# A change to a kernel

A Trainium2 kernel in Tile for eight cores. Each change is traced through the code before it is run; then its result is given, and at the end why.

## The inputs

From the reference program:

~~~python
kernel_name = 'mk_seq_preln_d1_jaxref_r8_c82277'
_drawn_inputs = setup_float32
def setup_float32(seed: int=0):
    np.random.seed(seed)
    _w = jnp.asarray
    def _L0_attn_setup():
        import jax, jax.numpy as jnp
        import numpy as np
        D_ATT_IN = 128
        NUM_HEADS = 16
        D_Q = 64
        D_V = 64
        D_MODEL = 128
        def _trunc_normal(key, shape, std):
            return jax.random.truncated_normal(key, -3.0, 3.0, shape, dtype=jnp.float32) * std
        key = jax.random.key(0)
        k_x, k_q, k_k, k_v, k_o = jax.random.split(key, 5)
        def init_w(k, out_f, in_f):
            s = np.sqrt(2.0 / (in_f + out_f))
            return _trunc_normal(k, (out_f, in_f), s)
        return {'in_features': jax.random.normal(k_x, (4, 256, D_ATT_IN), dtype=jnp.float32), 'w_q': init_w(k_q, NUM_HEADS * D_Q, D_ATT_IN), 'w_k': init_w(k_k, NUM_HEADS * D_Q, D_ATT_IN), 'w_v': init_w(k_v, NUM_HEADS * D_V, D_ATT_IN), 'w_o': init_w(k_o, D_MODEL, NUM_HEADS * D_V)}
    _L0_attn_in = _L0_attn_setup()
    def _L0_ffn_setup():
        import jax, jax.numpy as jnp
        import numpy as np
        E, K, D, H = (8, 2, 128, 256)
        B, S = (1, 128)
        def _grouped_swiglu(x_sorted, counts, w1, w2, w3):
            if hasattr(jax.lax, 'ragged_dot'):
                gs = counts.astype(jnp.int32)
                h = jax.nn.silu(jax.lax.ragged_dot(x_sorted, w1, gs)) * jax.lax.ragged_dot(x_sorted, w3, gs)
                return jax.lax.ragged_dot(h, w2, gs)
            pos = jnp.arange(x_sorted.shape[0])
            eid = jnp.searchsorted(jnp.cumsum(counts), pos, side='right')
            out = jnp.zeros((x_sorted.shape[0], w2.shape[-1]), x_sorted.dtype)
            for e in range(w1.shape[0]):
                xm = jnp.where((eid == e)[:, None], x_sorted, 0.0)
                he = jax.nn.silu(xm @ w1[e]) * (xm @ w3[e])
                out = out + he @ w2[e]
            return out
        key = jax.random.key(0)
        k0, k1, k2, k3, k4 = jax.random.split(key, 5)
        sD = 1.0 / np.sqrt(D)
        sH = 1.0 / np.sqrt(H)
        return {'hidden_states': jax.random.normal(k0, (B, S, D), jnp.float32), 'gate_w': jax.random.normal(k1, (E, D), jnp.float32) * sD, 'w1': jax.random.normal(k2, (E, D, H), jnp.float32) * sD, 'w2': jax.random.normal(k3, (E, H, D), jnp.float32) * sH, 'w3': jax.random.normal(k4, (E, D, H), jnp.float32) * sD}
    _L0_ffn_in = _L0_ffn_setup()
    _d = {'L0_attn_in_features': _L0_attn_in['in_features'], 'L0_attn_w_q': _L0_attn_in['w_q'], 'L0_attn_w_k': _L0_attn_in['w_k'], 'L0_attn_w_v': _L0_attn_in['w_v'], 'L0_attn_w_o': _L0_attn_in['w_o'], 'L0_ffn_gate_w': _L0_ffn_in['gate_w'], 'L0_ffn_w1': _L0_ffn_in['w1'], 'L0_ffn_w2': _L0_ffn_in['w2'], 'L0_ffn_w3': _L0_ffn_in['w3']}
    _x0 = _d['L0_attn_in_features']
    _d['L0_attn_in_features'] = jax.random.normal(jax.random.fold_in(jax.random.key(0), 1), (4, 1024, 128), dtype=_x0.dtype)
    del _x0
    return _d
def setup_float32(seed=0):
    import zlib
    import numpy as np
    out = dict(_drawn_inputs(seed))
    spreads = {}
    factors = {}
    for name, (base, spread) in spreads.items():
        noise = np.random.default_rng([zlib.crc32(name.encode()), seed]).standard_normal(out[name].shape)
        drawn = base * np.exp(spread * noise) if base else spread * noise
        out[name] = jnp.asarray(drawn.astype(out[name].dtype))
    for name, factor in factors.items():
        out[name] = (out[name] * factor).astype(out[name].dtype)
    return out
def setup_inputs():
    return {k: jnp.asarray(v).astype(jnp.bfloat16) for k, v in setup_float32(0).items()}
~~~

## The kernel

This version passes the check below. Lines that stand in the diff are not repeated here, as marked.

~~~python
from contextlib import ExitStack
import concourse.bass as bass
from concourse import mybir
F32 = mybir.dt.float32
BF16 = mybir.dt.bfloat16
# ... lines 6 to 12 stand in the diff
    nc = tc.nc
    x = ins["L0_attn_in_features"]
    wq, wk, wv, wo = (ins["L0_attn_w_" + c] for c in "qkvo")
# ... lines 16 to 179 stand in the diff
                        start=False,
# ... lines 181 to 337 stand in the diff
~~~

## The check

Each version is built for the chip and then run in the instruction-level simulator with its race detector on. The run must end, and the outputs must be finite and agree with the reference within bounds. A version can fail by a data race, a semaphore race, a deadlock, NaN or inf, wrong values, a read of memory that it has not written, or a refusal by the build. The simulator fills memory that was never written with NaN and refuses most reads of bytes that still belong to an earlier tile. Tile gives a tile its slot at its first write; tiles of one tag take their slots in the order in which the code first writes them, while other ready work may be reordered; a deadlock over slots is found when the kernel is built.

## Change 1, to the kernel above

~~~diff
--- before.py
+++ after.py
@@ -6,7 +6,9 @@
 AF = mybir.ActivationFunctionType
 OP = mybir.AluOpType
 AX = mybir.AxisListType
+ET = mybir.EngineType
 NEG = -1e30
+WARM = 10
 def input_shard_spec():
     return {"L0_attn_in_features": (("core_a", "core_b"), None, None)}
 def kernel(tc, ins, outs):
@@ -16,164 +18,181 @@
     gw, w1, w2, w3 = (ins["L0_ffn_" + c] for c in ("gate_w", "w1", "w2", "w3"))
     out = outs[0]
     act = nc.scalar.activation
+    mm = nc.tensor.matmul
     with ExitStack() as es:
         cp = es.enter_context(tc.sbuf_pool(name="const", bufs=1))
         wp = es.enter_context(tc.sbuf_pool(name="work", bufs=3))
-        nc.scalar.preload_act_table_set("natural_log_exp_and_others")
-        xall = cp.tile([128, 8, 128], BF16, name="xall")
-        xr = x[0].rearrange("(j p) d -> p j d", p=128)
+        dp = es.enter_context(tc.tile_pool(name="dram", bufs=1, space=bass.MemoryType.DRAM))
+        psM = es.enter_context(tc.psum_pool(name="psM", bufs=1))
+        psO = es.enter_context(tc.psum_pool(name="psO", bufs=1))
+        xall = cp.tile([128, 4, 2, 128], BF16, name="xall")
+        xr = x[0].rearrange("(t p r) d -> p t r d", t=4, r=2)
         wqs = cp.tile([128, 8, 128], BF16, name="wqs")
         wks = cp.tile([128, 8, 128], BF16, name="wks")
         wvs = cp.tile([128, 8, 128], BF16, name="wvs")
         wos = cp.tile([128, 128, 8], BF16, name="wos")
-        xq = cp.tile([128, 4, 128], BF16, name="xq")
-        gws = cp.tile([8, 128], BF16, name="gws")
+        gws = cp.tile([128, 128], BF16, name="gws")
         w1s = cp.tile([128, 8, 128, 2], BF16, name="w1s")
         w3s = cp.tile([128, 8, 128, 2], BF16, name="w3s")
         w2s = cp.tile([128, 8, 2, 128], BF16, name="w2s")
-        nc.sync.dma_start(out=xall[:, 0:4], in_=xr[:, 0:4])
-        nc.scalar.dma_start(out=xall[:, 4:8], in_=xr[:, 4:8])
-        nc.sync.dma_start(out=wks[:], in_=wk.rearrange("(p c) i -> p c i", c=8))
-        nc.scalar.dma_start(out=wqs[:], in_=wq.rearrange("(p c) i -> p c i", c=8))
-        nc.sync.dma_start(out=wos[:], in_=wo.rearrange("m (p c) -> m p c", c=8))
-        nc.sync.dma_start(out=wvs[:], in_=wv.rearrange("(p c) i -> p c i", c=8))
-        nc.sync.dma_start(out=gws[:], in_=gw[:, :])
-        h_sp = nc.sync.partition_id() % 2
-        nc.sync.dma_start(
-            out=xq[:],
-            in_=x[0].rearrange("(t p hh) d -> hh p t d", t=4, hh=2)[bass.ds(h_sp, 1)].rearrange("a p t d -> (a p) t d"),
-        )
-        nc.sync.dma_start(out=w1s[:], in_=w1.rearrange("e d (p c) -> d e p c", c=2))
-        nc.sync.dma_start(out=w3s[:], in_=w3.rearrange("e d (p c) -> d e p c", c=2))
-        nc.sync.dma_start(out=w2s[:], in_=w2.rearrange("e (p c) d -> p e c d", c=2))
-        ident = cp.tile([128, 128], BF16, name="ident")
-        nc.gpsimd.memset(ident[:], 0.0)
-        nc.gpsimd.affine_select(
-            out=ident[:], in_=ident[:], compare_op=OP.not_equal, fill=1.0, base=0, pattern=[[-1, 128]], channel_multiplier=1
-        )
-        eps = cp.tile([128, 1], F32, name="eps")
-        nc.vector.memset(eps[:], 1e-5)
-        V = cp.tile([128, 8, 132], BF16, name="V")
-        nc.vector.memset(V[:, :, 128:129], 1.0)
-        h_pe = nc.tensor.partition_id() % 2
-        h_pl = nc.gpsimd.partition_id() % 2
-        mw = cp.tile([128, 257], BF16, name="mw")
-        nc.gpsimd.memset(mw[:], 0.0)
-        nc.gpsimd.affine_select(
-            out=mw[:], in_=mw[:], compare_op=OP.is_ge, fill=NEG, base=1, pattern=[[-1, 257]], channel_multiplier=2
-        )
-        maskS = cp.tile([128, 256], BF16, name="maskS")
-        nc.gpsimd.tensor_copy(maskS[:], mw[:, bass.ds(1 - h_pl, 256)])
-        mt = cp.tile([128, 192, 2], BF16, name="mt")
-        nc.gpsimd.memset(mt[:], 0.0)
-        mtf = mt[:].rearrange("k z two -> k (z two)")
-        nc.gpsimd.affine_select(
-            out=mtf, in_=mtf, compare_op=OP.is_ge, fill=NEG, base=-128, pattern=[[1, 384]], channel_multiplier=-1
-        )
-        maskT = cp.tile([128, 2, 128], BF16, name="maskT")
-        for kb in range(2):
-            nc.gpsimd.tensor_copy(
-                maskT[:, kb], mt[:, 64 * (1 - kb) : 64 * (1 - kb) + 128, bass.ds(h_pl, 1)].rearrange("k z a -> k (z a)")
-            )
+        xq = cp.tile([128, 4, 128], BF16, name="xq")
         xn = cp.tile([128, 8, 128], BF16, name="xn")
-        xnT = cp.tile([128, 1024], BF16, name="xnT")
+        xnT = cp.tile([128, 8, 128], BF16, name="xnT")
         A = cp.tile([128, 128], BF16, name="A")
         B = cp.tile([128, 128], BF16, name="B")
         woT = cp.tile([128, 8, 128], BF16, name="woT")
         gwT = cp.tile([128, 8], BF16, name="gwT")
         QT = cp.tile([128, 4, 128], BF16, name="QT")
-        def ln_stats(src, n):
-            st = wp.tile([128, n, 6], F32, name="st%d" % n)
-            mv = wp.tile([128, n, 2], F32, name="mv%d" % n)
-            ls = wp.tile([128, n], F32, name="ls%d" % n)
-            rs = wp.tile([128, n], F32, name="rs%d" % n)
-            nm = wp.tile([128, n], F32, name="nm%d" % n)
-            for j in range(n):
-                nc.vector.bn_stats(out=st[:, j], in_=src(j))
-                nc.vector.bn_aggr(out=mv[:, j], in_=st[:, j])
-            act(ls[:], mv[:, :, 1], AF.Ln, bias=eps[:])
-            act(rs[:], ls[:], AF.Exp, scale=-0.5)
-            nc.vector.scalar_tensor_tensor(nm[:], mv[:, :, 0], -1.0, rs[:], OP.mult, OP.mult)
-            return mv, rs, nm
-        def apply_v(dst, src, st, j):
-            mv, rs, nm = st
-            nc.vector.tensor_scalar(dst, src, rs[:, j : j + 1], nm[:, j : j + 1], OP.mult, OP.add)
-        def apply_s(dst, src, st, j):
-            mv, rs, nm = st
-            act(dst, src, AF.Identity, scale=rs[:, j : j + 1], bias=nm[:, j : j + 1])
-        with tc.psum_pool(name="ps0", bufs=1) as ps0:
-            a_ps = ps0.tile([128, 128], F32, name="a_ps")
-            for hf in range(2):
-                st = ln_stats(lambda j: xall[:, 4 * hf + j], 4)
-                for j in range(4):
-                    (apply_v if j < 2 else apply_s)(xn[:, 4 * hf + j], xall[:, 4 * hf + j], st, j)
-                t_ps = ps0.tile([128, 4, 128], BF16, name="t_ps%d" % hf)
-                for j in range(4):
-                    nc.tensor.transpose(t_ps[:, j], xn[:, 4 * hf + j], ident[:])
-                if hf == 0:
-                    for c in range(8):
-                        nc.tensor.matmul(a_ps[:], wqs[:, c], wks[:, c], start=c == 0, stop=c == 7)
-                    nc.scalar.mul(A[:], a_ps[:], 1.0 / 32.0)
-                    nc.vector.tensor_copy(xnT[:, 0:512], t_ps[:].rearrange("p j q -> p (j q)"))
+        V = cp.tile([128, 8, 132], BF16, name="V")
+        eps = cp.tile([128, 1], F32, name="eps")
+        zero = cp.tile([128, 512], BF16, name="zero")
+        ident = cp.tile([128, 128], BF16, name="ident")
+        maskS = cp.tile([128, 2, 128], BF16, name="maskS")
+        maskT = cp.tile([128, 2, 128], BF16, name="maskT")
+        x1 = cp.tile([128, 4, 128], F32, name="x1")
+        xn2T = cp.tile([128, 4, 128], BF16, name="xn2T")
+        wrp = [cp.tile([128, 128], BF16, name="wrp%d" % i) for i in range(2)]
+        every = cp.tile([128, 4, 8, 128], BF16, name="every")
+        def ln_stats(blocks, key):
+            n = len(blocks)
+            st = cp.tile([128, n, 6], F32, name="st" + key)
+            mv = cp.tile([128, n, 2], F32, name="mv" + key)
+            ls = cp.tile([128, n], F32, name="ls" + key)
+            rs = cp.tile([128, n], F32, name="rs" + key)
+            nm = cp.tile([128, n], F32, name="nm" + key)
+            def stats(i):
+                nc.vector.bn_stats(out=st[:, i], in_=blocks[i])
+                nc.vector.bn_aggr(out=mv[:, i], in_=st[:, i])
+            def rstd():
+                act(ls[:], mv[:, :, 1], AF.Ln, bias=eps[:])
+                act(rs[:], ls[:], AF.Exp, scale=-0.5)
+            def shift():
+                nc.vector.scalar_tensor_tensor(nm[:], mv[:, :, 0], -1.0, rs[:], OP.mult, OP.mult)
+            def apply(eng, dst, i):
+                sc, b = rs[:, i : i + 1], nm[:, i : i + 1]
+                if eng == "a":
+                    act(dst, blocks[i], AF.Identity, scale=sc, bias=b)
                 else:
-                    nc.scalar.copy(xnT[:, 512:1024], t_ps[:].rearrange("p j q -> p (j q)"))
-                q_ps = ps0.tile([128, 2, 128], F32, name="q_ps%d" % hf)
-                nc.tensor.matmul(
-                    q_ps[:].rearrange("d t q -> d (t q)"),
+                    e = nc.vector if eng == "v" else nc.gpsimd
+                    e.tensor_scalar(dst, blocks[i], sc, b, OP.mult, OP.add)
+            return stats, rstd, shift, apply
+        nc.scalar.preload_act_table_set("natural_log_exp_and_others")
+        nc.sync.dma_start(out=xall[:, 0:2], in_=xr[:, 0:2])
+        nc.scalar.dma_start(out=xall[:, 2:4], in_=xr[:, 2:4])
+        nc.sync.dma_start(out=wks[:], in_=wk.rearrange("(p c) i -> p c i", c=8))
+        nc.scalar.dma_start(out=wqs[:], in_=wq.rearrange("(p c) i -> p c i", c=8))
+        nc.sync.dma_start(out=wos[:], in_=wo.rearrange("m (p c) -> m p c", c=8))
+        nc.sync.dma_start(out=wvs[:], in_=wv.rearrange("(p c) i -> p c i", c=8))
+        nc.vector.memset(zero[:], 0.0)
+        nc.vector.memset(eps[:], 1e-5)
+        nc.vector.memset(V[:, :, 128:129], 1.0)
+        nc.vector.memset(gws[:], 0.0)
+        for i in range(2):
+            nc.vector.memset(wrp[i][:], 0.0)
+        nc.sync.dma_start(out=gws[0:8, :], in_=gw[:, :])
+        nc.sync.dma_start(out=w1s[:], in_=w1.rearrange("e d (p c) -> d e p c", c=2))
+        nc.sync.dma_start(out=w3s[:], in_=w3.rearrange("e d (p c) -> d e p c", c=2))
+        nc.sync.dma_start(out=w2s[:], in_=w2.rearrange("e (p c) d -> p e c d", c=2))
+        nc.gpsimd.memset(ident[:], 0.0)
+        nc.gpsimd.affine_select(
+            out=ident[:], in_=ident[:], compare_op=OP.not_equal, fill=1.0, base=0, pattern=[[-1, 128]], channel_multiplier=1
+        )
+        h_pl = nc.gpsimd.partition_id() % 2
+        mwS = cp.tile([128, 129], BF16, name="mwS")
+        mwT = cp.tile([128, 129], BF16, name="mwT")
+        nc.gpsimd.memset(mwS[:], 0.0)
+        nc.gpsimd.affine_select(
+            out=mwS[:], in_=mwS[:], compare_op=OP.is_ge, fill=NEG, base=0, pattern=[[-1, 129]], channel_multiplier=1
+        )
+        nc.gpsimd.memset(mwT[:], 0.0)
+        nc.gpsimd.affine_select(
+            out=mwT[:], in_=mwT[:], compare_op=OP.is_ge, fill=NEG, base=-1, pattern=[[1, 129]], channel_multiplier=-1
+        )
+        nc.gpsimd.tensor_copy(maskS[:, 0], mwS[:, 0:128])
+        nc.gpsimd.tensor_copy(maskS[:, 1], mwS[:, bass.ds(1 - h_pl, 128)])
+        nc.gpsimd.tensor_copy(maskT[:, 0], mwT[:, 1:129])
+        nc.gpsimd.tensor_copy(maskT[:, 1], mwT[:, bass.ds(h_pl, 128)])
+        h_pe = nc.tensor.partition_id() % 2
+        xblk = [xall[:, j // 2, j % 2] for j in range(8)]
+        L0 = ln_stats(xblk[0:4], "a")
+        L1 = ln_stats(xblk[4:8], "b")
+        with tc.manual_schedule(engines={ET.PE, ET.Activation, ET.DVE}):
+            ps0 = es.enter_context(ExitStack())
+            p0p = ps0.enter_context(tc.psum_pool(name="ps0", bufs=1))
+            a_ps = p0p.tile([128, 128], F32, name="a_ps")
+            t0_ps = p0p.tile([128, 4, 128], BF16, name="t0_ps")
+            t1_ps = p0p.tile([128, 4, 128], BF16, name="t1_ps")
+            q1_ps = p0p.tile([128, 2, 128], F32, name="q1_ps")
+            q0_ps = p0p.tile([128, 2, 128], F32, name="q0_ps")
+            warm = p0p.tile([128, 512], F32, name="warm")
+            for i in range(WARM):
+                mm(warm[:], zero[:, 0:128], zero[:], start=True, stop=True)
+            for i in range(4):
+                L0[0](i)
+            L0[1]()
+            L1[0](0)
+            L1[0](1)
+            L0[2]()
+            L0[3]("v", xn[:, 0], 0)
+            L0[3]("a", xn[:, 2], 2)
+            L0[3]("p", xn[:, 3], 3)
+            L0[3]("v", xn[:, 1], 1)
+            for c in range(8):
+                mm(a_ps[:], wqs[:, c], wks[:, c], start=c == 0, stop=c == 7)
+            nc.scalar.mul(A[:], a_ps[:], 1.0 / 32.0)
+            for j in (0, 1, 2, 3):
+                nc.tensor.transpose(t0_ps[:, j], xn[:, j], ident[:])
+            L1[0](2)
+            L1[0](3)
+            nc.scalar.copy(xnT[:, 0:4], t0_ps[:])
+            def q_proj(q_ps, hf):
+                mm(
+                    q_ps[:],
                     A[:],
-                    xnT[:, 512 * hf : 512 * hf + 512]
-                    .rearrange("d (q hh) -> d q hh", hh=2)[:, :, bass.ds(h_pe, 1)]
-                    .rearrange("d q a -> d (q a)"),
+                    xnT[:, 4 * hf : 4 * hf + 4]
+                    .rearrange("d (t r) q -> d t r q", r=2)[:, :, bass.ds(h_pe, 1), :]
+                    .rearrange("d t a q -> d t (a q)"),
                     start=True,
                     stop=True,
                 )
-                nc.scalar.copy(QT[:, 2 * hf : 2 * hf + 2], q_ps[:])
-        x1 = cp.tile([128, 4, 128], F32, name="x1")
-        xn2T = cp.tile([128, 4, 128], BF16, name="xn2T")
-        wr = cp.tile([128, 4, 8], BF16, name="wr")
-        with tc.psum_pool(name="psS", bufs=2, reuse_waits="tile") as psS, tc.psum_pool(
-            name="psT", bufs=1, reuse_waits="tile"
-        ) as psT, tc.psum_pool(name="psO", bufs=1, reuse_waits="tile") as psO:
-            def scores(t):
+            q_proj(q0_ps, 0)
+            L1[1]()
+            L1[2]()
+            nc.scalar.copy(QT[:, 0:2], q0_ps[:])
+            L1[3]("v", xn[:, 4], 0)
+            L1[3]("p", xn[:, 6], 2)
+            L1[3]("v", xn[:, 5], 1)
+            L1[3]("p", xn[:, 7], 3)
+            nc.gpsimd.tensor_copy(xq[:], xall[:, :, bass.ds(h_pl, 1), :].rearrange("p t a d -> p t (a d)"))
+            ps0.close()
+            psA = es.enter_context(ExitStack())
+            psS = psA.enter_context(tc.psum_pool(name="psS", bufs=2, reuse_waits="tile"))
+            psT = psA.enter_context(tc.psum_pool(name="psT", bufs=1, reuse_waits="tile"))
+            def scores(s_ps, t):
                 nk = 2 * t + 2
-                s_ps = psS.tile([128, 1024], F32, name="s_ps")
                 for b in range(0, nk, 4):
                     n = min(4, nk - b)
                     last = b + n == nk
-                    nc.tensor.matmul(
-                        s_ps[:, b * 128 : (b + n) * 128],
-                        QT[:, t],
-                        xnT[:, b * 128 : (b + n) * 128],
-                        start=True,
-                        stop=not last,
-                    )
+                    mm(s_ps[:, b : b + n], QT[:, t], xnT[:, b : b + n], start=True, stop=not last)
                     if last:
-                        nc.tensor.matmul(
-                            s_ps[:, nk * 128 - 256 : nk * 128], ident[:], maskS[:], start=False, stop=True
-                        )
-                negm = wp.tile([128, 1], BF16, name="negm")
-                nc.vector.tensor_reduce(negm[:], s_ps[:, 0 : nk * 128], AX.X, OP.max, negate=True)
+                        mm(s_ps[:, nk - 2 : nk], ident[:], maskS[:], start=False, stop=True)
+            def rowmax(s_ps, t):
+                negm = cp.tile([128, 1], BF16, name="negm%d" % t)
+                nc.vector.tensor_reduce(
+                    negm[:], s_ps[:, 0 : 2 * t + 2].rearrange("q j k -> q (j k)"), AX.X, OP.max, negate=True
+                )
                 return negm
-            def probs(t, negm):
+            def scores_t(st_ps, t):
                 nk = 2 * t + 2
-                st_ps = psT.tile([128, 8, 128], F32, name="st_ps")
+                for b in range(0, nk, 4):
+                    for j in range(b, min(b + 4, nk)):
+                        mm(st_ps[:, j], xnT[:, j], QT[:, t], start=j == b, stop=False, skip_group_check=True)
+                mm(st_ps[:, nk - 2 : nk], ident[:], maskT[:], start=False, stop=False, skip_group_check=True)
+            def sub_max(st_ps, t, negm):
+                nk = 2 * t + 2
                 for b in range(0, nk, 4):
                     n = min(4, nk - b)
-                    last = b + n == nk
-                    for j in range(n):
-                        nc.tensor.matmul(
-                            st_ps[:, b + j],
-                            xnT[:, (b + j) * 128 : (b + j + 1) * 128],
-                            QT[:, t],
-                            start=j == 0,
-                            stop=False,
-                            skip_group_check=True,
-                        )
-                    if last:
-                        nc.tensor.matmul(
-                            st_ps[:, nk - 2 : nk], ident[:], maskT[:], start=False, stop=False, skip_group_check=True
-                        )
-                    nc.tensor.matmul(
+                    mm(
                         st_ps[:, b : b + n],
                         negm[:].to_broadcast([128, 128]),
                         ident[:].unsqueeze(1).to_broadcast([128, n, 128]),
@@ -181,157 +200,224 @@
                         stop=True,
                         skip_group_check=True,
                     )
-                pt = wp.tile([128, 8, 128], BF16, name="pt")
-                act(pt[:, 0:nk], st_ps[:, 0:nk], AF.Exp)
+            def probs(st_ps, t):
+                nk = 2 * t + 2
+                pt = cp.tile([128, nk, 128], BF16, name="pt%d" % t)
+                act(pt[:], st_ps[:, 0:nk], AF.Exp)
                 return pt
             def attend(t, pt):
                 nk = 2 * t + 2
-                o_ps = psO.tile([128, 129], F32, name="o_ps")
+                o_ps = psO.tile([128, 129], F32, name="o")
                 for j in range(nk):
-                    nc.tensor.matmul(o_ps[:], pt[:, j], V[:, j, 0:129], start=j == 0, stop=j == nk - 1)
-                rd = wp.tile([128, 1], F32, name="rd")
+                    mm(o_ps[:], pt[:, j], V[:, j, 0:129], start=j == 0, stop=j == nk - 1)
+                return o_ps
+            def residual(t, o_ps):
+                rd = cp.tile([128, 1], F32, name="rd%d" % t)
                 nc.vector.reciprocal(rd[:], o_ps[:, 128:129])
                 nc.vector.scalar_tensor_tensor(x1[:, t], o_ps[:, 0:128], rd[:], xq[:, t], OP.mult, OP.add)
-            def route(hf):
-                st = ln_stats(lambda j: x1[:, 2 * hf + j], 2)
-                xn2 = wp.tile([128, 2, 128], BF16, name="xn2")
-                apply_v(xn2[:, 0], x1[:, 2 * hf], st, 0)
-                apply_s(xn2[:, 1], x1[:, 2 * hf + 1], st, 1)
-                tt_ps = psO.tile([128, 2, 128], BF16, name="misc")
+            s01 = psS.tile([128, 8, 128], F32, name="s")
+            st01 = psT.tile([128, 8, 128], F32, name="st")
+            scores(s01[:, 0:4], 0)
+            scores(s01[:, 4:8], 1)
+            m0 = rowmax(s01[:, 0:4], 0)
+            scores_t(st01[:, 0:4], 0)
+            scores_t(st01[:, 4:8], 1)
+            sub_max(st01[:, 0:4], 0, m0)
+            for j in range(4):
+                nc.tensor.transpose(t1_ps[:, j], xn[:, 4 + j], ident[:])
+            pt0 = probs(st01[:, 0:4], 0)
+            m1 = rowmax(s01[:, 4:8], 1)
+            nc.vector.tensor_copy(xnT[:, 4:8], t1_ps[:])
+            sub_max(st01[:, 4:8], 1, m1)
+            q_proj(q1_ps, 1)
+            nc.scalar.copy(QT[:, 2:4], q1_ps[:])
+            pt1 = probs(st01[:, 4:8], 1)
+            w_ps = psM.tile([128, 8, 128], BF16, name="m")
+            for c in range(8):
+                nc.tensor.transpose(w_ps[:, c], wos[:, :, c], ident[:])
+            s2 = psS.tile([128, 8, 128], F32, name="s")
+            scores(s2, 2)
+            nc.vector.tensor_copy(woT[:, 0:4], w_ps[:, 0:4])
+            nc.scalar.copy(woT[:, 4:8], w_ps[:, 4:8])
+            m2 = rowmax(s2, 2)
+            b_ps = psO.tile([128, 128], F32, name="o")
+            for c in range(8):
+                mm(b_ps[:], wvs[:, c], woT[:, c], start=c == 0, stop=c == 7)
+            nc.scalar.copy(B[:], b_ps[:])
+            st2 = psT.tile([128, 8, 128], F32, name="st")
+            scores_t(st2, 2)
+            s3 = psS.tile([128, 8, 128], F32, name="s")
+            scores(s3, 3)
+            def values(half, eng):
+                v_ps = psM.tile([128, 4, 128], F32, name="m")
+                for j in range(4):
+                    mm(v_ps[:, j], xnT[:, half * 4 + j], B[:], start=j == 0, stop=j == 3, skip_group_check=True)
+                eng(V[:, half * 4 : half * 4 + 4, 0:128], v_ps[:])
+            values(0, nc.scalar.copy)
+            sub_max(st2, 2, m2)
+            pt2 = probs(st2, 2)
+            m3 = rowmax(s3, 3)
+            o0 = attend(0, pt0)
+            residual(0, o0)
+            L2 = ln_stats([x1[:, 0], x1[:, 1]], "c")
+            L3 = ln_stats([x1[:, 2], x1[:, 3]], "d")
+            L2[0](0)
+            values(1, nc.scalar.copy)
+            o1 = attend(1, pt1)
+            st3 = psT.tile([128, 8, 128], F32, name="st")
+            scores_t(st3, 3)
+            sub_max(st3, 3, m3)
+            residual(1, o1)
+            L2[0](1)
+            L2[1]()
+            pt3 = probs(st3, 3)
+            L2[2]()
+            xn2 = cp.tile([128, 4, 128], BF16, name="xn2")
+            def norm_t(L, hf, e0, e1):
+                L[3](e0, xn2[:, 2 * hf], 0)
+                L[3](e1, xn2[:, 2 * hf + 1], 1)
+                tt_ps = psM.tile([128, 2, 128], BF16, name="m")
                 for u in range(2):
-                    nc.tensor.transpose(tt_ps[:, u], xn2[:, u], ident[:])
-                nc.scalar.copy(xn2T[:, 2 * hf : 2 * hf + 2], tt_ps[:])
-                l_ps = psO.tile([128, 2, 8], F32, name="misc")
+                    nc.tensor.transpose(tt_ps[:, u], xn2[:, 2 * hf + u], ident[:])
+                nc.vector.tensor_copy(xn2T[:, 2 * hf : 2 * hf + 2], tt_ps[:])
+                l_ps = psM.tile([128, 2, 8], F32, name="m")
                 for u in range(2):
-                    nc.tensor.matmul(
-                        l_ps[:, u], xn2T[:, 2 * hf + u], gwT[:], start=u == 0, stop=u == 1, skip_group_check=True
-                    )
-                lg = wp.tile([128, 2, 8], F32, name="lg")
+                    mm(l_ps[:, u], xn2T[:, 2 * hf + u], gwT[:], start=u == 0, stop=u == 1, skip_group_check=True)
+                return l_ps
+            wb = [cp.tile([128, 2, 8, 128], BF16, name="wb%d" % i) for i in range(2)]
+            def route(hf, l_ps):
+                k = str(hf)
+                top = cp.tile([128, 2, 8], F32, name="top" + k)
+                lg = cp.tile([128, 2, 8], F32, name="lg" + k)
+                df = cp.tile([128, 2, 8], F32, name="df" + k)
+                ex = cp.tile([128, 2, 8], F32, name="ex" + k)
+                sl = cp.tile([128, 2, 8], F32, name="sl" + k)
+                sm = cp.tile([128, 2], F32, name="sm" + k)
+                rsm = cp.tile([128, 2], F32, name="rsm" + k)
                 nc.vector.tensor_copy(lg[:], l_ps[:])
-                top = wp.tile([128, 2, 8], F32, name="top")
                 for u in range(2):
                     nc.vector.max(out=top[:, u], in_=lg[:, u])
-                df = wp.tile([128, 2, 8], F32, name="df")
                 nc.vector.tensor_tensor(df[:], lg[:], top[:, :, 0:1].to_broadcast([128, 2, 8]), OP.subtract)
-                ex = wp.tile([128, 2, 8], F32, name="ex")
-                act(ex[:], df[:], AF.Exp)
-                sl = wp.tile([128, 2, 8], F32, name="sl")
                 nc.vector.tensor_tensor(sl[:], lg[:], top[:, :, 1:2].to_broadcast([128, 2, 8]), OP.is_ge)
-                sm = wp.tile([128, 2], F32, name="sm")
+                if hf == 0:
+                    act(ex[:], df[:], AF.Exp)
+                else:
+                    th = cp.tile([128, 2, 8], F32, name="th")
+                    act(th[:], df[:], AF.Tanh, scale=0.5)
+                    nc.vector.tensor_scalar(ex[:], th[:], -1.0, 1.0, OP.mult, OP.add)
+                    nc.vector.reciprocal(ex[:], ex[:])
+                    nc.vector.scalar_tensor_tensor(ex[:], th[:], 1.0, ex[:], OP.add, OP.mult)
                 nc.vector.tensor_reduce(sm[:], ex[:], AX.X, OP.add)
-                rsm = wp.tile([128, 2], F32, name="rsm")
                 nc.vector.reciprocal(rsm[:], sm[:])
                 nc.vector.tensor_tensor(sl[:], sl[:], ex[:], OP.mult)
                 nc.vector.tensor_tensor(
-                    wr[:, 2 * hf : 2 * hf + 2], sl[:], rsm[:].unsqueeze(2).to_broadcast([128, 2, 8]), OP.mult
+                    wrp[hf][:, 0:16].rearrange("p (u e) -> p u e", u=2),
+                    sl[:],
+                    rsm[:].unsqueeze(2).to_broadcast([128, 2, 8]),
+                    OP.mult,
                 )
-            m0 = scores(0)
-            p0 = probs(0, m0)
-            m1 = scores(1)
-            p1 = probs(1, m1)
-            w_ps = psO.tile([128, 8, 128], BF16, name="misc")
-            for c in range(8):
-                nc.tensor.transpose(w_ps[:, c], wos[:, :, c], ident[:])
-            nc.scalar.copy(woT[:], w_ps[:])
-            b_ps = psO.tile([128, 128], F32, name="misc")
-            for c in range(8):
-                nc.tensor.matmul(b_ps[:], wvs[:, c], woT[:, c], start=c == 0, stop=c == 7)
-            nc.scalar.copy(B[:], b_ps[:])
-            def values(half):
-                v_ps = psO.tile([128, 4, 128], F32, name="misc")
-                for j in range(4):
-                    jj = half * 4 + j
-                    nc.tensor.matmul(
-                        v_ps[:, j],
-                        xnT[:, jj * 128 : (jj + 1) * 128],
-                        B[:],
-                        start=j == 0,
-                        stop=j == 3,
+                r_ps = psM.tile([128, 128], BF16, name="m")
+                nc.tensor.transpose(r_ps[:], wrp[hf][:], ident[:])
+                wT = cp.tile([16, 128], BF16, name="wT" + k)
+                nc.vector.tensor_copy(wT[:], r_ps[0:16, :])
+                wd = dp.tile([16, 128], BF16, name="wd" + k)
+                nc.sync.dma_start(out=wd[:], in_=wT[:])
+                nc.sync.dma_start(
+                    out=wb[hf][:].rearrange("p u e q -> p (u e q)"),
+                    in_=wd[:].rearrange("a q -> (a q)").unsqueeze(0).to_broadcast([128, 2048]),
+                )
+            g_ps = psM.tile([128, 128], BF16, name="m")
+            nc.tensor.transpose(g_ps[:], gws[:], ident[:])
+            nc.vector.tensor_copy(gwT[:], g_ps[:, 0:8])
+            lp0 = norm_t(L2, 0, "v", "a")
+            o2 = attend(2, pt2)
+            route(0, lp0)
+            residual(2, o2)
+            L3[0](0)
+            o3 = attend(3, pt3)
+            residual(3, o3)
+            L3[0](1)
+            L3[1]()
+            L3[2]()
+            nc.scalar.preload_act_table_set("silu_and_others")
+            psA.close()
+            outv = out.rearrange("b (t p hh) d -> t p b (hh d)", t=4, hh=2)
+            group = [list(range(8))]
+            ph = es.enter_context(tc.psum_pool(name="ph", bufs=3, reuse_waits="tile"))
+            cc = es.enter_context(tc.collective(replica_groups=group, shared_outs=[every[:]], sems=4))
+            xw = [cp.tile([128, 8, 2, 128], BF16, name="xw%d" % i) for i in range(2)]
+            def weigh(hf, ep, eng):
+                eng.tensor_tensor(
+                    xw[hf][:, 2 * ep : 2 * ep + 2],
+                    wb[hf][:].rearrange("p u e q -> p e u q")[:, 2 * ep : 2 * ep + 2],
+                    xn2T[:, 2 * hf : 2 * hf + 2].unsqueeze(1).to_broadcast([128, 2, 2, 128]),
+                    OP.mult,
+                )
+            def up1(hf, e):
+                h1 = ph.tile([128, 2, 256], F32, name="h1")
+                for c in range(2):
+                    mm(
+                        h1[:, c],
+                        w1s[:, e, :, c],
+                        xn2T[:, 2 * hf : 2 * hf + 2],
+                        start=c == 0,
+                        stop=c == 1,
                         skip_group_check=True,
                     )
-                nc.scalar.copy(V[:, half * 4 : half * 4 + 4, 0:128], v_ps[:])
-            values(0)
-            attend(0, p0)
-            attend(1, p1)
-            m2 = scores(2)
-            p2 = probs(2, m2)
-            values(1)
-            g_ps = psO.tile([128, 8], BF16, name="misc")
-            nc.tensor.transpose(g_ps[:], gws[:], ident[0:8, 0:8])
-            nc.vector.tensor_copy(gwT[:], g_ps[:])
-            m3 = scores(3)
-            p3 = probs(3, m3)
-            route(0)
-            attend(2, p2)
-            attend(3, p3)
-            route(1)
-        every = cp.tile([128, 4, 8, 128], BF16, name="every")
-        outv = out.rearrange("b (t p hh) d -> t p b (hh d)", t=4, hh=2)
-        group = [list(range(8))]
-        with tc.psum_pool(name="ph", bufs=2, reuse_waits="tile") as ph, tc.psum_pool(
-            name="pw", bufs=2, reuse_waits="tile"
-        ) as pw, tc.psum_pool(name="py", bufs=2, reuse_waits="tile") as py, tc.collective(
-            replica_groups=group, shared_outs=[every[:]], sems=4
-        ) as cc:
-            for hf in range(2):
-                xh = xn2T[:, 2 * hf : 2 * hf + 2].rearrange("p u q -> p (u q)")
-                xw = wp.tile([128, 8, 256], BF16, name="xw")
-                for ep in range(4):
-                    w_ps = pw.tile([128, 2, 2, 128], F32, name="w_ps")
-                    for e2 in range(2):
-                        for u in range(2):
-                            e = 2 * ep + e2
-                            nc.tensor.matmul(
-                                w_ps[:, e2, u],
-                                wr[:, 2 * hf + u, e : e + 1].to_broadcast([128, 128]),
-                                ident[:],
-                                start=e2 == 0 and u == 0,
-                                stop=e2 == 1 and u == 1,
-                                skip_group_check=True,
-                            )
-                    wv_ = w_ps[:].rearrange("p e u q -> p e (u q)")
-                    xb = xh.unsqueeze(1).to_broadcast([128, 2, 256])
-                    if ep % 2 == 0:
-                        nc.vector.tensor_tensor(xw[:, 2 * ep : 2 * ep + 2], wv_, xb, OP.mult)
-                    else:
-                        wb = wp.tile([128, 2, 256], BF16, name="wb")
-                        nc.scalar.copy(wb[:], wv_)
-                        nc.gpsimd.tensor_tensor(xw[:, 2 * ep : 2 * ep + 2], wb[:], xb, OP.mult)
-                y_ps = py.tile([128, 2, 128], F32, name="y_ps")
-                for e in range(8):
-                    h1 = ph.tile([128, 2, 256], F32, name="h1")
-                    h3 = ph.tile([128, 2, 256], F32, name="h3")
+                return h1
+            def up3(hf, e):
+                h3 = ph.tile([128, 2, 256], F32, name="h3")
+                for c in range(2):
+                    mm(h3[:, c], w3s[:, e, :, c], xw[hf][:, e], start=c == 0, stop=c == 1, skip_group_check=True)
+                return h3
+            def gate(h1, h3):
+                s = wp.tile([128, 2, 256], BF16, name="s")
+                act(s[:], h1[:], AF.Silu)
+                g = wp.tile([128, 2, 256], BF16, name="g")
+                nc.vector.tensor_tensor(g[:], h3[:], s[:], OP.mult)
+                return g
+            def down(y_ps, e, g):
+                for u in range(2):
                     for c in range(2):
-                        nc.tensor.matmul(
-                            h1[:, c], w1s[:, e, :, c], xh, start=c == 0, stop=c == 1, skip_group_check=True
+                        mm(
+                            y_ps[:, u],
+                            g[:, c, u * 128 : (u + 1) * 128],
+                            w2s[:, e, c],
+                            start=e == 0 and c == 0 and u == 0,
+                            stop=e == 7 and c == 1,
+                            skip_group_check=True,
                         )
-                    for c in range(2):
-                        nc.tensor.matmul(
-                            h3[:, c], w3s[:, e, :, c], xw[:, e], start=c == 0, stop=c == 1, skip_group_check=True
-                        )
-                    s = wp.tile([128, 2, 256], BF16, name="s")
-                    act(s[:], h1[:], AF.Silu)
-                    g = wp.tile([128, 2, 256], BF16, name="g")
-                    nc.vector.tensor_tensor(g[:], h3[:], s[:], OP.mult)
-                    for u in range(2):
-                        for c in range(2):
-                            nc.tensor.matmul(
-                                y_ps[:, u],
-                                g[:, c, u * 128 : (u + 1) * 128],
-                                w2s[:, e, c],
-                                start=e == 0 and c == 0 and u == 0,
-                                stop=e == 7 and c == 1,
-                                skip_group_check=True,
-                            )
+            def finish(hf, y_ps):
                 for u in range(2):
                     t = 2 * hf + u
-                    mine = wp.tile([128, 128], BF16, name="mine", bufs=4)
+                    mine = cp.tile([128, 128], BF16, name="mine%d" % t)
                     nc.vector.tensor_tensor(mine[:], y_ps[:, u], x1[:, t], OP.add)
                     inc = cc.remote_dma_broadcast_einops(
                         every[:, t], mine[:], remote_sem=cc.sems[t], repeat="R p f -> S p R f"
                     )
                     cc.wait_inc(cc.sems[t], inc, acquire=[every[:, t]])
-                    eng = nc.sync if u == 0 else nc.scalar
-                    eng.dma_start(
-                        out=outv[t], in_=every[:, t].rearrange("p (b hh) d -> p b (hh d)", hh=2)
-                    )
+                    nc.sync.dma_start(out=outv[t], in_=every[:, t].rearrange("p (b hh) d -> p b (hh d)", hh=2))
+            for ep in range(4):
+                weigh(0, ep, nc.vector if ep < 2 else nc.gpsimd)
+            steps = [(hf, e) for hf in range(2) for e in range(8)]
+            hs, gs = {}, {}
+            y_ps = {}
+            for i in range(len(steps) + 2):
+                if i < len(steps):
+                    hf, e = steps[i]
+                    hs[i] = (up1(hf, e), up3(hf, e))
+                if i == 2:
+                    lp1 = norm_t(L3, 1, "v", "a")
+                if i == 4:
+                    route(1, lp1)
+                    for ep in range(4):
+                        weigh(1, ep, nc.gpsimd)
+                if 1 <= i <= len(steps):
+                    gs[i - 1] = gate(*hs.pop(i - 1))
+                if i >= 2:
+                    hf, e = steps[i - 2]
+                    if e == 0:
+                        y_ps[hf] = psO.tile([128, 2, 128], F32, name="o")
+                    down(y_ps[hf], e, gs.pop(i - 2))
+                    if e == 7:
+                        finish(hf, y_ps[hf])
~~~

### Trace

1. Hunks in order.
   - Constants: `ET` and `WARM` are added.
   - Layout and pools: `xall` becomes [128,4,2,128] with rows `(t p r)`. The pools `dram` and `psM` are added, `psO` moves to the top, and `gws` is padded to 128 rows.
   - Masks and `xq`: masks are rebuilt from `mwS` and `mwT`, and `xq` is copied out of `xall` instead of loaded.
   - Schedule: everything from the `ps0` pool on moves under `tc.manual_schedule` for PE, Activation and DVE.
   - PSUM: `ps0` has six tags and is closed before `t1_ps` and `q1_ps` are written. `psS`/`psT` come next, then `ph` with three buffers.
   - Routing: weights go through a DRAM tile `wd` and a broadcast load into `wb`. Half 1 gets exp from tanh.
   - Expert loop: it is pipelined over 16 steps, and all output DMAs are on sync.

2. Do the new key order and masks agree? Block j=2t+r holds rows 256t+2k+r, and a query is row 256t+2q+h. The key is allowed when 2k+r ≤ 2q+h.
   - r=0 needs k≤q. r=1 needs k<q for h=0 and k≤q for h=1.
   - `mwS` keeps q−z≥0. `mwS[:, 0:128]` gives k≤q. `bass.ds(1 - h_pl, 128)` gives k+1≤q for h=0 and k≤q for h=1.
   - `mwT` keeps z−k−1≥0. `mwT[:, 1:129]` gives q≥k. `bass.ds(h_pl, 128)` gives q≥k+1 or q≥k.
   - Slices end at most at 129, the tile width. All four masks match.
   - `xq` takes r=h of `xall`, which is the row the old load fetched. `V` rows come from the same `xnT` blocks, so the permuted key order is consistent.

3. PSUM banks.
   - `psM` tag m holds at most 8·128·2 = 2048 B, one bank. `psO` tag o holds at most 1 KiB, one bank.
   - `ps0` has a, t0, t1, q1, q0 and warm, six banks; 6+2=8.
   - After `ps0.close()`, `psS` has 2 slots of two banks and `psT` has one of two: 6+2=8.
   - `ph` has h1 and h3 with three banks each: 6+2=8. Everything fits exactly.

4. Do `t1_ps` and `q1_ps`, written after `ps0.close()`, collide with `psS` or `psT`?
   - With addresses in declaration order, a,t0 lie under `psS` slot 0, t1,q1 under slot 1, and q0,warm under `psT`.
   - `s01` takes slot 0, whose last readers are `nc.scalar.mul(A[:], a_ps[:], ...)` and `nc.scalar.copy(xnT[:, 0:4], t0_ps[:])`, both earlier. `st01` lies over q0 and warm, whose last accesses are earlier too.
   - `s2` takes slot 1 and stands after `nc.vector.tensor_copy(xnT[:, 4:8], t1_ps[:])` and `nc.scalar.copy(QT[:, 2:4], q1_ps[:])`, so waiting on those tiles makes no cycle.
   - If addresses followed first writes instead, t1 and q1 would lie under `st01`, which would be bad. The declaration places q1 before q0 against their order of use. The printed lines do not settle how the builder treats a first write after the close, so a residue stays.

5. Scores, by hand.
   - t=0: nk=2, one matmul into `s01[:, 0:2]`, mask on blocks 0:2. t=1: blocks 4:8, the second bank, mask on its last two.
   - t=2: b=0 takes four blocks, b=4 takes two, mask on 4:6. t=3: mask on 6:8.
   - In `scores_t`, `start=j == b` clears a bank's bits once. Later blocks find clear bits and overwrite, then mask and `sub_max` accumulate. The Trainium skill's PSUM page states this idiom of a single first clear per bank with disjoint columns.
   - `probs` and `rowmax` read only 0:nk, all written.

6. Is there a cycle in the fixed order of PE, ACT and DVE?
   - PE: `sub_max(st01[:, 4:8], 1, m1)` needs `m1`, which precedes the `xnT` copy on DVE. `q_proj(q1_ps, 1)` needs that copy. ACT does `pt0`, the `QT` copy, then `pt1`, each fed by earlier PE work.
   - `s3` needs slot 0 freed by `m0` and `m1`; both are past. `st3` needs `pt2`'s read, which is emitted earlier.
   - Tag o: b, o0, o1, o2, o3, `y_ps[0]`, `y_ps[1]`, and each reader is emitted before the next writer.
   - Tag m: w, v, v, g, tt, l, r, tt, l, r. `route(0, lp0)` copies `l_ps` before `r_ps` is written. No cycle is found.

7. Routing round trip.
   - `wrp[hf]` is zeroed, then columns 0:16 are written as (u e). The transpose gives rows u·8+e, `wT` takes 16 of them, and `wd` flattens to 2048 = 2·8·128, which is `wb` as (u e q). Order agrees.
   - The load of `wb` reads DRAM that the previous DMA wrote. Both go through tile `wd`, so the dependency is recorded and the second waits for completion, which queue order would not provide.
   - `gws` is zeroed before its eight rows arrive, so the 128-wide transpose reads no unwritten bytes. `g_ps[:, 0:8]` is the right part.

8. Tanh form: exp(d) = (1+th)/(1−th) with th=tanh(d/2) and d≤0. The denominator −th+1 lies in [1,2], so no division by zero. For very negative d the result tends to 0 with tanh's small absolute error. Step closes on `scale=0.5`.

9. Expert loop.
   - i=0 takes h slot 0; i=1 slot 1, gate(0); i=2 slot 2, gate(1), down(0). i=3 reuses slot 0, read by gate(0) at i=1.
   - i=4 runs `route(1, lp1)` and queues the Pool `weigh`. i=8 is the first user of `xw[1]`. i=9 ends half 0 with `finish`. i=10 first writes `y_ps[1]`, after the DVE adds read `y_ps[0]`. i=17 ends.
   - `g` needs two or three of three slots. Each down reads a `g` made one trip earlier.
   - `down` starts only at e=0, c=0, u=0. The u=1 columns then have clear bits, so no stale sum.

10. Operand legality.
    - Pool work in `weigh` and `apply` touches SBUF only. `gate` has one PSUM input. Transposes keep BF16.
    - `weigh` has three free dimensions, which fit three 3-D patterns.
    - `up1` gives `h1[:, c]` of [128,256] a moving operand [128,2,128]. The previous code flattened it with `(u q)`. Counts agree at 256. The Trainium skill does not say whether a builder compares shapes, so a refusal remains possible.

11. Collective: `every[:, t]` is sent with its own `cc.sems[t]` and awaited with `acquire=[every[:, t]]` before the sync store. The store's move from scalar to sync removes no wait. `finish(0)` does not depend on the sends of half 1, so peers cannot block each other there.

12. No certain fault was found. The riskiest access is the write of `t1_ps` and `q1_ps` after `ps0.close()`. It closes on `s01` lying over a,t0 and on `s2` coming after both copies. Next come the unflattened moving operands. The forecast is that the version passes, with a build refusal or a slot deadlock as the main remaining risks.

Verdict before the run: it passes the check (chance of passing: 70 in 100).

### Result

The version deadlocked.

~~~text
concourse.bass_interp.DeadlockException: Deadlock detected!
Core 0, ins I-253, BassTilePoolBoundary (release boundary of pool ps0) from kernel.py::167 deadlocked waiting for instruction I-287, InstMatmult from kernel.py::149 to complete in instruction I-253
Core 0, ins I-253, BassTilePoolBoundary (release boundary of pool ps0) from kernel.py::167 deadlocked waiting for instruction I-278, InstMatmult from kernel.py::227 to complete in instruction I-253
Core 0, ins I-253, BassTilePoolBoundary (release boundary of pool ps0) from kernel.py::167 deadlocked waiting for instruction I-288, InstTensorCopy from kernel.py::233 to complete in instruction I-253
Core 0, ins I-253, BassTilePoolBoundary (release boundary of pool ps0) from kernel.py::167 deadlocked waiting for instruction I-285, InstTensorCopy from kernel.py::230 to complete in instruction I-253
Core 0, ins I-253, BassTilePoolBoundary (release boundary of pool ps0) from kernel.py::167 deadlocked waiting for instruction I-279, InstMatmult from kernel.py::227 to complete in instruction I-253
Core 0, ins I-253, BassTilePoolBoundary (release boundary of pool ps0) from kernel.py::167 deadlocked waiting for instruction I-812, BassTileRelease from test.py::544 to start in instruction I-253
Core 0, ins I-253, BassTilePoolBoundary (release boundary of pool ps0) from concourse/k
~~~

## Trying a fix

I-253 is the release boundary of pool `ps0`, from `ps0.close()` (line 167). It waits for I-278 and I-279, transposes into `t1_ps` (227); I-285, the copy into `xnT[:, 4:8]` (230); I-287, the `q1_ps` matmul in `q_proj` (149); and I-288, the copy into `QT[:, 2:4]` (233). It also names release I-812; the list is cut. All five accesses follow the close. In the fixed PE order, `scores(s01[:, 0:4], 0)` comes before those transposes and needs banks that the boundary frees, so neither side moves. Step 4 checked overlap tile by tile and missed the pool-wide wait. The change set this off by keeping `t1_ps` and `q1_ps` in `p0p`. They need banks that outlive the close. `psM` and `psO` have one idle bank each; closing later would leave no room for `s01`.

~~~diff
--- before.py
+++ after.py
@@ -122,6 +122,6 @@
             a_ps = p0p.tile([128, 128], F32, name="a_ps")
             t0_ps = p0p.tile([128, 4, 128], BF16, name="t0_ps")
-            t1_ps = p0p.tile([128, 4, 128], BF16, name="t1_ps")
-            q1_ps = p0p.tile([128, 2, 128], F32, name="q1_ps")
+            t1_ps = psM.tile([128, 4, 128], BF16, name="m")
+            q1_ps = psO.tile([128, 2, 128], F32, name="o")
             q0_ps = p0p.tile([128, 2, 128], F32, name="q0_ps")
             warm = p0p.tile([128, 512], F32, name="warm")
~~~

`ps0` keeps four tiles, all last used before its close. The later phase still takes 6+2=8 banks. `t1_ps` and `q1_ps` need 1 KiB each and enlarge no tag. `w_ps` waits for the `xnT` copy and `b_ps` for the `QT` copy, both emitted earlier, so no new cycle appears. `psA.close()` follows every use of its tiles. Faults hidden behind this deadlock, in routing, the unflattened operands or the collective, are the main risk. Chance of passing: 80 in 100.

The patched version passed the check.

The run confirms that taking `t1_ps` and `q1_ps` out of `ps0` cures the deadlock; the patched version was not run on a chip. Both tiles moved together, so neither move is proven alone. The patch keeps the order of the change. It gives up the two tiles' own banks: `w_ps` now waits for the copy out of `t1_ps`, and `b_ps` for the copy out of `q1_ps`. The hidden faults that the forecast feared did not show.

## Why change 1 failed

A pool's release boundary waits for every user of the pool's tiles, those written after the close included. This comes from the message, which names late users. The opposite wait, of the first scores for the boundary, is not named in it and is likely: the six banks that `psS` and `psT` need are the six that `ps0` holds. Before the change each `ps0` use lay inside its `with` block, so no user followed the release.

On a chip. The build stops while the instructions are being ordered, so no program exists and nothing reaches a chip.

The trace in hindsight. Step 4 reached the right lines and asked the wrong question. It compared bank addresses and assumed that each new tile waits only for the old tile beneath it, while the close belongs to the whole pool. It left a first write after the close as a residue, and step 12 then counted it as closed, though it rightly kept "a slot deadlock" among the remaining risks.

Step 6 declared "No cycle is found" without putting the close among the waits. Step 3's own sum, 6+2=8 before and after, shows that no bank was left outside the pools, and step 1 had already noted that `ps0` is closed before `t1_ps` and `q1_ps` are written.

The operand-shape doubt in step 10 concerns lines that the patched version keeps, and it passed.

To carry over. When a change closes a PSUM pool explicitly under a fixed engine order, list every access to each of its tiles; if one comes, by that order or by its data, after work that needs the pool's banks, the pool's release and that work wait on each other.
